# A change to a kernel

A Trainium2 kernel in raw Bass. Each change is traced through the code before it is run; then its result is given, and at the end why.

## The inputs

From the reference program:

~~~python
kernel_name = 'mk_decoder_postln_d1_seqx_r4_83a4ff'
~~~

The reference program's inputs, by name, type and shape:

~~~text
x: float32 [32, 256, 256]
ctx_1024: float32 [32, 120, 256]
L0_attn_basis: float32 [256, 256]
L0_attn_q_coeffs: float32 [64, 256]
L0_attn_k_coeffs: float32 [64, 256]
L0_attn_v_coeffs: float32 [64, 256]
L0_attn_o_coeffs: float32 [64, 256]
L0_attn_decay_logit: float32 []
L0_attn_out_scale: float32 []
L0_xattn_Wq: float32 [256, 256]
L0_xattn_Wk: float32 [256, 256]
L0_xattn_Wv: float32 [256, 256]
L0_xattn_Wcq: float32 [256, 256]
L0_xattn_Wck: float32 [256, 256]
L0_xattn_Wcv: float32 [256, 256]
L0_xattn_gamma: float32 [256]
L0_xattn_beta: float32 [256]
L0_xattn_W1: float32 [256, 256]
L0_xattn_b1: float32 [256]
L0_ffn_router_w: float32 [16, 256]
L0_ffn_router_b: float32 [16]
L0_ffn_w1: float32 [1024, 256]
L0_ffn_b1: float32 [1024]
L0_ffn_w2: float32 [256, 1024]
L0_ffn_b2: float32 [256]
~~~

## The kernel

This version passes the check below. Parts that the changes do not touch are left out, as marked.

~~~python
from contextlib import ExitStack
import concourse.bass as bass
from concourse import mybir
ALU = mybir.AluOpType
ACT = mybir.ActivationFunctionType
AX = mybir.AxisListType
F32 = mybir.dt.float32
F32R = mybir.dt.float32r
BF16 = mybir.dt.bfloat16
P = 128
BIG = 1e30
EPS_BLOCK = 1e-5
EPS_XATTN = 1e-3
# ... lines 14 to 22 left out
def decoder_kernel(nc, x, xT, ctxT, basisT, qcT, kcT, vcT, ocT, decay_logit, out_scale,
                   WqT, WkT, Wv, WcqT, WckT, Wcv, gamma, beta, gammaC, betaC, W1, b1, rwT, rb, w1T, fb1, w2T, fb2, out):
    NB, S, E = x.shape
    SC = ctxT.shape[2]
    KC = E // P
    TC = S // P
    CH = qcT.shape[1]
    FF = w1T.shape[1]
    FC = FF // P
    NBLK = rwT.shape[1]
    BLK = FF // NBLK
    TOPK = NBLK // 4
    assert S == 256 and E == 256 and FC == 8
    SCALE = float(E) ** -0.5
    LAG = max(lag for _, lag in ORDER)
    SENT = 4
    NE = NBLK + SENT
    ctx = ExitStack()
    with ctx:
        def sb(name, shape, dt=F32):
            return ctx.enter_context(nc.sbuf_tensor(name, shape, dt))
        def sem(name):
            return ctx.enter_context(nc.semaphore(name))
        def bank(name):
            return ctx.enter_context(nc.psum_tensor(name, [P, 512], F32))
        pA, pB, pV, pC, pD, pE = (bank(n) for n in ("pA", "pB", "pV", "pC", "pD", "pE"))
        pH = [bank("pH0"), bank("pH1")]
        ident = sb("ident", [P, P])
        ident_bf = sb("ident_bf", [P, P], BF16)
        causal_bf = sb("causal_bf", [P, P], BF16)
        dmask = sb("dmask", [P, 384])
        qkv_w = sb("qkv_w", [P, KC, 3 * CH])
        o_wT = sb("o_wT", [CH, E])
        M_hi, M_lo = sb("M_hi", [P, KC, E], F32R), sb("M_lo", [P, KC, E], F32R)
        Wv_hi, Wv_lo = sb("Wv_hi", [P, KC, E], F32R), sb("Wv_lo", [P, KC, E], F32R)
        McT = sb("McT", [P, KC, E])
        Wcv_sb = sb("Wcv_sb", [P, KC, E])
        W1_hi, W1_lo = sb("W1_hi", [P, KC, E], F32R), sb("W1_lo", [P, KC, E], F32R)
        w1_hi, w1_lo = sb("w1_hi", [P, KC, FF], F32R), sb("w1_lo", [P, KC, FF], F32R)
        w2_hi, w2_lo = sb("w2_hi", [P, FC, E], F32R), sb("w2_lo", [P, FC, E], F32R)
        rw_sb = sb("rw_sb", [P, KC, NBLK])
        rb_row = sb("rb_row", [P, TC, NBLK])
        g_row, be_row = sb("g_row", [P, TC, E]), sb("be_row", [P, TC, E])
        b1_row, b2_row = sb("b1_row", [P, TC, E]), sb("b2_row", [P, TC, E])
        g_col, be_col = sb("g_col", [P, KC]), sb("be_col", [P, KC])
# ... lines 68 to 83 stand in the diff
        qT, kT = sb("qT", [CH, S]), sb("kT", [CH, S])
        v_sb = sb("v_sb", [P, TC, CH])
        dsc = sb("dsc", [P, 384])
# ... lines 87 to 93 stand in the diff
        V = shared(2)
        pr = sb("pr", [P, 384])
        prT = sb("prT", [P, 384])
        nmax, ssum, rsum = sb("nmax", [P, TC]), sb("ssum", [P, TC]), sb("rsum", [P, TC])
        asum = shared(3)
        z2 = shared(8)
        hg = shared(4)
        h = [sb(f"h_{i}", [P, TC, E]) for i in range(2)]
        N_sb = [sb(f"N_sb{i}", [P, KC, SC]) for i in range(2)]
        Vc = [sb(f"Vc{i}", [P, E]) for i in range(2)]
# ... lines 104 to 107 left out
        csum = shared(5)
        z3 = shared(6)
        h2g = shared(7)
        h2 = [sb(f"h2_{i}", [P, TC, E]) for i in range(2)]
        z3T_hi, z3T_lo = sb("z3T_hi", [P, KC, S], F32R), sb("z3T_lo", [P, KC, S], F32R)
        fpre = sb("fpre", [P, TC, E])
        fsum = sb("fsum", [P, TC, E])
        z4 = sb("z4", [P, TC, E])
# ... lines 116 to 122 stand in the diff
        logit = sb("logit", [P, TC, NBLK])
        lmax = sb("lmax", [P, TC])
        prob = sb("prob", [P, TC, NE])
        top8 = sb("top8", [P, TC, 8])
        top4 = sb("top4", [P, TC, 8])
        struck = sb("struck", [P, TC, NE])
        nmask = sb("nmask", [P, TC, NBLK], BF16)
# ... lines 130 to 153 stand in the diff
        s_hhi = [sem(f"s_hid_hi{f}") for f in range(4)]
        s_hlo = [sem(f"s_hid_lo{f}") for f in range(4)]
        s_stat = {k: sem(f"s_stat{k}") for k in LN}
        s_mv = {k: sem(f"s_mv{k}") for k in LN}
        s_ve = {k: sem(f"s_ve{k}") for k in LN}
        s_rstd = {k: sem(f"s_rstd{k}") for k in LN}
        s_ln = {k: sem(f"s_ln{k}") for k in LN}
        def after(eng, which, n):
            if not isinstance(n, int) or n > 0:
                eng.wait_ge(which, n)
        def after_apart(eng, which, n, own):
            if not isinstance(n, int):
                n = eng.snap(n)
                eng.wait_ge(own, 1)
            after(eng, which, n)
        def loads(b, par):
            return 8 * (b - par) + 16
        def run(eng, steps, tail=None):
# ... lines 172 to 181 left out
            with eng.Fori(first, NB - 1, 2) as i:
                turn(i, 0)
# ... lines 184 to 227 stand in the diff
                after(sp, s["qkv_mm"], b - 1)
                sp.dma_start(xT_sb[par][:, :, :], xT[b].rearrange("(k p) t -> p k t", p=P)).then_inc(s_xT[par], 16)
                after(sp, s["ctx_mm"], b - 1)
                sp.dma_start(ctx_sb[par][:, :, :], ctxT[b].rearrange("(k p) t -> p k t", p=P)).then_inc(s_ctx[par], 16)
# ... lines 232 to 240 stand in the diff
                    store(j, (par + lag + 1) % 2)
            first = LAG + 2 + LAG % 2
# ... lines 243 to 246 left out
                turn(i + 1, 1)
            for i in range(NB, NB + lag + 1):
# ... lines 249 to 300 stand in the diff
                after(pool, s_ve[k], b + 1)
                pool.tensor_tensor(rstd[k][:, :], ve[k][:, :], half[:, :], ALU.pow).then_inc(s_rstd[k], 1)
            def affine(z, zg, out_t, s_g, s_b, b):
                pool.tensor_tensor(zg[:, :, :], z[:, :, :], g_row[:, :, :], ALU.mult).then_inc(s_g, 1)
                after(pool, s_g, b + 1)
                pool.tensor_tensor(out_t[:, :, :], zg[:, :, :], be_row[:, :, :], ALU.add).then_inc(s_b, 1)
# ... lines 307 to 314 left out
            def cpv(b, par):
                norm_scale(3, b, eps_xattn)
            def ln3(b, par):
# ... lines 318 to 324 stand in the diff
            def w1(b, par):
                norm_scale(4, b, eps_xattn)
# ... lines 327 to 335 left out
                pool.tensor_tensor(x2b[par][:, :, :], x2[:, :, :], b2_row[:, :, :], ALU.add).then_inc(s["x2b"], 1)
# ... lines 337 to 340 left out
        def _(pe):
            def product(out_ap, terms):
                for n, (lhs, rhs) in enumerate(terms):
                    mm = pe.matmul(out_ap, lhs, rhs, start=(n == 0), stop=(n == len(terms) - 1))
                return mm
            def split(lhs_hi, lhs_lo, rhs_hi, rhs_lo):
# ... lines 347 to 372 stand in the diff
                for c in range(TC):
                    mm = product(pA[:, S + CH * c:S + CH * c + CH],
                                 [(xT_sb[par][:, k, cols(c)], qkv_w[:, k, 2 * CH:3 * CH]) for k in range(KC)])
                mm.then_inc(s["qkv_mm"], 1)
            def sc(b, par):
                after(pe, s["v"], b + 1)
                product(pA[:, 0:256], [(kT[:, P:S], qT[:, :])])
                product(pA[:, 256:384], [(kT[:, 0:P], qT[:, 0:P])]).then_inc(s["sc_mm"], 1)
            def ret_(b, par):
                after(pe, s["dsc"], b + 1)
                pe.matmul(pA[0:CH, 0:S], v_sb[:, 1, :], dsc[:, 0:256], start=True, stop=False)
# ... lines 384 to 394 stand in the diff
                    product(pV[:, SC * c:SC * c + SC],
                            [(McT[:, k, cols(c)], ctx_sb[par][:, k, :]) for k in range(KC)])
                product(pV[0:SC, 256:512], [(ctx_sb[par][:, k, :], Wcv_sb[:, k, :]) for k in range(KC)])\
                    .then_inc(s["ctx_mm"], 1)
            def turned(bank_ap, src):
                for k in range(KC):
                    for c in range(TC):
# ... lines 402 to 411 stand in the diff
                    for k in range(KC):
                        terms += split(M_hi[:, k, cols(c)], M_lo[:, k, cols(c)], x1T_hi[:, k, :], x1T_lo[:, k, :])
# ... lines 414 to 419 stand in the diff
                    terms = []
                    for k in range(KC):
                        terms += split(x1T_hi[:, k, cols(c)], x1T_lo[:, k, cols(c)], Wv_hi[:, k, :], Wv_lo[:, k, :])
                    mm = product(pV[:, cols(c, E)], terms)
                mm.then_inc(s["v_mm"], 1)
            def s_(b, par):
# ... lines 426 to 431 left out
                pe.matmul(pB[:, 256:384], ident_bf[:, :], causal_bf[:, :], start=False, stop=True)\
                    .then_inc(s["s_mm"], 1)
            def pt(b, par):
                after(pe, s["ssum"], b + 1)
                for c in range(3):
                    mm = pe.transpose(pB[:, cols(c)], pr[:, cols(c)], ident[:, :])
                mm.then_inc(s["pt_mm"], 1)
            def pv(b, par):
                after(pe, s["prT"], b + 1)
                after(pe, s["V"], b + 1)
# ... lines 442 to 453 stand in the diff
                mm.then_inc(s["cs_mm"], 1)
            def cpt(b, par):
                after(pe, s["csm"], b + 1)
                for c in range(TC):
                    mm = pe.transpose(pC[0:SC, cols(c)], prc[:, c, :], ident[:, :])
                mm.then_inc(s["cpt_mm"], 1)
            def cpv(b, par):
                after(pe, s["prcT"], b + 1)
                after(pe, s["Vc"], b + 1)
                for c in range(TC):
# ... lines 464 to 473 stand in the diff
                    for k in range(KC):
                        terms += split(z3T_hi[:, k, cols(c)], z3T_lo[:, k, cols(c)], W1_hi[:, k, :], W1_lo[:, k, :])
# ... lines 476 to 485 stand in the diff
                                 [(x2T[:, k, cols(c)], rw_sb[:, k, :]) for k in range(KC)])
                mm.then_inc(s["lg_mm"], 1)
            def mt(b, par):
                after(pe, s["nmask"], b + 1)
                for c in range(TC):
                    mm = pe.transpose(pE[0:NBLK, cols(c, 64)].bitcast(BF16), nmask[:, c, :], ident_bf[:, :])
# ... lines 492 to 497 stand in the diff
                        after(pe, s["ysum"], b)
                    elif f == 1:
# ... lines 500 to 502 left out
                    for n in range(2):
# ... lines 504 to 508 left out
                        mm = product(pH[f % 2][:, cols(n, S)], terms)
                    mm.then_inc(s_hmm[f], 1)
# ... lines 511 to 516 stand in the diff
                        terms += split(hid_hi[:, k, cols(c)], hid_lo[:, k, cols(c)], w2_hi[:, k, :], w2_lo[:, k, :])
                    for n, (lhs, rhs) in enumerate(terms):
                        if n == 18 and c == 0:
                            after(pe, s_hlo[3], b + 1)
                        mm = pe.matmul(pH[0][:, cols(c, E)], lhs, rhs, start=(n == 0), stop=(n == len(terms) - 1))
                    if c == TC - 1:
                        mm.then_inc(s["y_mm"], 1)
# ... lines 524 to 526 left out
                         h0=hidden(0), h1=hidden(1), h2=hidden(2), h3=hidden(3), y0=output(0), y1=output(1)))
        def flat(t):
# ... lines 529 to 563 stand in the diff
                after(act, s["x1Tl"], b + 1)
                act.activation(flat(x1T), pB[:, :], ACT.Copy).then_inc(s["x1T"], 1)
# ... lines 566 to 592 left out
                copy(prcT[0:SC, :], pC[0:SC, 0:S], s["cpt_mm"], b + 1, s["prcT"])
            def z3t(b, par):
# ... lines 595 to 601 stand in the diff
                after(act, s["struck"], b)
                for c in range(TC):
                    a = act.activation(prob[:, c, 0:NBLK], logit[:, c, :], ACT.Exp, bias=lmax[:, c:c + 1])
                a.then_inc(s["prob"], 1)
# ... lines 606 to 614 left out
                return step
            run(act, dict(qkv=qkv, ret=ret_, ctx=ctx_, x1t=x1t, g=g, v=v, s=s_, pt=pt, zt=zt, cs=cs, cpt=cpt, z3t=z3t,
# ... lines 617 to 657 stand in the diff
            def stats(k, src, s_src, b):
                after(dve, s_src, b + 1)
# ... lines 660 to 666 stand in the diff
            def normed(k, dst, src, b):
                after(dve, s_rstd[k], b + 1)
# ... lines 669 to 671 left out
                t.then_inc(s_ln[k], 1)
            def sc(b, par):
                after(dve, s["sc_mm"], b + 1)
                dve.tensor_tensor(dsc[:, :], pA[:, 0:384], dmask[:, :], ALU.mult).then_inc(s["dsc"], 1)
            def out1(b, par):
                dve.wait_ge(s_x[par], loads(b, par))
                after(dve, s["out1_mm"], b + 1)
                dve.tensor_tensor(flat(x1p), pA[:, :], flat(x_sb[par]), ALU.add).then_inc(s["x1p"], 1)
                stats(1, x1p, s["x1p"], b)
            def ln1(b, par):
# ... lines 682 to 687 stand in the diff
                after(dve, s["s_mm"], b + 1)
                dve.tensor_reduce(nmax[:, 0:1], pB[:, 256:384], AX.X, ALU.max, negate=True)
                dve.tensor_reduce(nmax[:, 1:2], pB[:, 0:256], AX.X, ALU.max, negate=True).then_inc(s["smax"], 1)
            def pv(b, par):
                after(dve, s["ssum"], b + 1)
                dve.reciprocal(rsum[:, :], ssum[:, :]).then_inc(s["rsum"], 1)
# ... lines 694 to 727 left out
                dve.tensor_tensor(flat(fpre), pD[:, :], flat(b1_row), ALU.add).then_inc(s["fpre"], 1)
# ... lines 729 to 748 left out
            def lg(b, par):
                after(dve, s["lg_mm"], b + 1)
                after(dve, s["prob"], b)
                dve.tensor_tensor(flat(logit), pE[:, 0:TC * NBLK], flat(rb_row), ALU.add).then_inc(s["logit"], 1)
# ... lines 753 to 765 stand in the diff
                after(dve, s["struck"], b + 1)
                dve.tensor_scalar(nmask[:, :, :], struck[:, :, 0:NBLK], -1.5, -BIG, ALU.is_gt, ALU.mult)\
                    .then_inc(s["nmask"], 1)
# ... lines 769 to 797 left out
    def flat(a):
        return np.ascontiguousarray(np.asarray(a).reshape(-1))
# ... lines 800 to 821 left out
~~~

## The check

Each version is built for the chip and then run in the instruction-level simulator with its race detector on. The run must end, and the outputs must be finite and agree with the reference within bounds. A version can fail by a data race, a semaphore race, a deadlock, NaN or inf, wrong values, a read of memory that it has not written, or a refusal by the build. The simulator fills memory that was never written with NaN and refuses most reads of bytes that still belong to an earlier tile.

## Change 1, to the kernel above

~~~diff
--- before.py
+++ after.py
@@ -68,16 +68,25 @@
         NX = NBLK + 3
         expand = sb("expand", [NX, FC, P], BF16)
         half, eps_block, eps_xattn = sb("half", [P, TC]), sb("eps_block", [P, TC]), sb("eps_xattn", [P, TC])
-        work = sb("work", [P, 10, 512])
+        work = sb("work", [P, 16, 512])
         def shared(n):
             return work[:, n, :].rearrange("p (a b) -> p a b", a=2)
         big1 = work[:, 0:4, :].rearrange("p n e -> p (n e)").rearrange("p (k f) -> p k f", k=KC)
+        big2 = work[:, 10:14, :].rearrange("p (n t) e -> p n t e", t=2).rearrange("p n t e -> p (n t e)")\
+            .rearrange("p (c e) -> p c e", c=FC)
         raw = {n: shared(4 + i) for i, n in enumerate("abcd")}
+        raw_v, raw_1 = shared(14), shared(15)
         basis_sb, coef = shared(8), shared(9)
         scal = sb("scal", [P, 8])
         be_wide = sb("be_wide", [P, KC, P])
         b1_parts = sb("b1_parts", [1, 3, FF], BF16)
         b1_rest = sb("b1_rest", [1, 2, FF])
+        powers = sb("powers", [P, 3])
+        power_of = sb("power_of", [P, 3])
+        decay_col = sb("decay_col", [P, 3])
+        power_step = sb("power_step", [P, 3], mybir.dt.int32)
+        mirror = sb("mirror", [P, 256])
+        power_dram = nc.dram_tensor("power_dram", (1, 3 * P), F32, kind="Internal")
         x_sb = [sb(f"x_sb{i}", [P, TC, E]) for i in range(2)]
         xT_sb = [sb(f"xT_sb{i}", [P, KC, S]) for i in range(2)]
         ctx_sb = [sb(f"ctx_sb{i}", [P, KC, SC]) for i in range(2)]
@@ -87,7 +96,7 @@
         ret = sb("ret", [CH, S])
         x1p = shared(0)
         x1 = [sb(f"x1_{i}", [P, TC, E]) for i in range(2)]
-        x1c = [sb(f"x1c_{i}", [P, TC, E]) for i in range(2)]
+        x1c = [shared(10 + i) for i in range(2)]
         x1T = sb("x1T", [P, KC, S])
         x1T_hi, x1T_lo = sb("x1T_hi", [P, KC, S], F32R), sb("x1T_lo", [P, KC, S], F32R)
         G = shared(1)
@@ -116,7 +125,7 @@
         z4g, z4b = sb("z4g", [P, TC, E]), shared(9)
         x2p = sb("x2p", [P, TC, E])
         x2 = sb("x2", [P, TC, E])
-        x2b = [sb(f"x2b_{i}", [P, TC, E]) for i in range(2)]
+        x2b = [shared(12 + i) for i in range(2)]
         x2T = sb("x2T", [P, KC, S])
         x2T_hi = [sb(f"x2T_hi{i}", [P, KC, S], F32R) for i in range(2)]
         x2T_lo = [sb(f"x2T_lo{i}", [P, KC, S], F32R) for i in range(2)]
@@ -130,24 +139,28 @@
         maskT = [sb(f"maskT{i}", [NX, S], BF16) for i in range(2)]
         hid_hi, hid_lo = sb("hid_hi", [P, FC, S], F32R), sb("hid_lo", [P, FC, S], F32R)
         ysum = sb("ysum", [P, TC, E])
-        o_sb = [sb(f"o_sb{i}", [P, TC, E]) for i in range(2)]
+        o_sb = [shared(14 + i) for i in range(2)]
         LN = range(1, 7)
         st = {k: sb(f"st{k}", [P, TC, 6]) for k in LN}
         mv = {k: sb(f"mv{k}", [P, TC, 2]) for k in LN}
         ve = {k: sb(f"ve{k}", [P, TC]) for k in LN}
         rstd = {k: sb(f"rstd{k}", [P, TC]) for k in LN}
-        s_ld, s_ld2, s_ld3 = sem("s_ld"), sem("s_ld2"), sem("s_ld3")
-        s_c = {e: sem(f"s_c_{e}") for e in ("pool", "pe", "act", "dve", "dma")}
-        s_chain = sem("s_chain")
+        loaded = {n: sem(f"loaded_{n}") for n in
+                  ("scal", "attn", "M", "Mc", "xattn", "b1", "w1", "w2", "rows")}
+        made = {n: sem(f"made_{n}") for n in
+                ("ident", "expand", "fills", "neg", "raised", "eneg", "decay", "powers", "pow_dma", "dmask",
+                 "attn_mm", "attn_w", "M_mm", "hi", "lo", "Mc_mm", "Mc",
+                 "be_wide", "be_mm", "b1_row", "ffn_hi", "ffn_lo",
+                 "bias_parts", "bias_rows")}
         s_x = [sem(f"s_x{i}") for i in range(2)]
         s_xT = [sem(f"s_xT{i}") for i in range(2)]
         s_ctx = [sem(f"s_ctx{i}") for i in range(2)]
         s_st = [sem(f"s_st{i}") for i in range(2)]
-        names = ("qkv_mm q k v sc_mm dsc ret_mm ret out1_mm x1p "
-                 "ctx_mm N Vc x1t_mm x1T x1Th x1Tl g_mm G v_mm V s_mm smax ssum pt_mm prT rsum pv_mm asum hg h "
+        names = ("qkv_mm v sc_mm dsc ret_mm ret out1_mm x1p "
+                 "ctx_mm Vc x1t_mm x1T x1Th x1Tl g_mm G v_mm V s_mm smax ssum pt_mm prT rsum pv_mm asum hg h "
                  "zt_mm hT cs_mm cmax csm cpt_mm prcT rsumc cpv_mm csum h2g h2 x1c "
                  "z3t_mm z3h z3l w1_mm fpre fsum z4g z4b x2p x2b "
-                 "x2t_mm x2T x2Th x2Tl lg_mm logit lmax prob top8 top4 struck nmask mt_mm maskT "
+                 "x2t_mm x2Th x2Tl lg_mm logit lmax prob top8 top4 struck nmask mt_mm maskT "
                  "y_mm ysum").split()
         s = {n: sem(f"s_{n}") for n in names}
         s_hmm = [sem(f"s_h_mm{f}") for f in range(4)]
@@ -184,44 +197,54 @@
                 turn(i + 1, 1)
             for i in range(NB, NB + LAG):
                 turn(i, i % 2)
-        def half_tile(t, c):
-            return t[:, c, :]
+        def ready(eng, b, *what):
+            if isinstance(b, int) and b == 0:
+                for name, n in what:
+                    eng.wait_ge(made[name], n)
         block = ctx.enter_context(nc.Block())
         @block.sync
         def _(sp):
             def rows(w):
                 return w.rearrange("(k p) n -> p k n", p=P)
-            def fetch(dst, src, landed=s_ld):
-                sp.dma_start(dst, src).then_inc(landed, 16)
-            fetch(basis_sb[:, :, :], rows(basisT))
-            for n, w in enumerate((qcT, kcT, vcT, ocT)):
-                fetch(coef[:, :, n * CH:(n + 1) * CH], rows(w))
-            fetch(scal[:, 0:1], decay_logit.partition_broadcast(P))
-            fetch(scal[:, 1:2], out_scale.partition_broadcast(P))
-            for n, w in zip("abcd", (WqT, WkT, WcqT, WckT)):
-                fetch(raw[n][:, :, :], rows(w))
-            fetch(g_col[:, :], gammaC)
-            fetch(be_col[:, :], betaC)
-            for t in range(TC):
-                fetch(g_row[:, t, :], gamma.partition_broadcast(P))
-                fetch(be_row[:, t, :], beta.partition_broadcast(P))
-                fetch(b1_row[:, t, :], b1.partition_broadcast(P))
-                fetch(b2_row[:, t, :], fb2.partition_broadcast(P))
-                fetch(rb_row[:, t, :], rb.partition_broadcast(P))
-            fetch(Wcv_sb[:, :, :], rows(Wcv))
-            fetch(rw_sb[:, :, :], rows(rwT))
-            fetch(b1_rest[:, 0, :], fb1.rearrange("(o n) -> o n", o=1))
-            fetch(big1[:, :, :], rows(w1T))
-            sp.wait_ge(s_c["pe"], 3)
-            fetch(raw["a"][:, :, :], rows(Wv), s_ld2)
-            fetch(raw["b"][:, :, :], rows(W1), s_ld2)
-            sp.wait_ge(s_c["dve"], 2)
-            fetch(big1[:, :, :].rearrange("p k (c n) -> p (k c) n", n=E), rows(w2T), s_ld3)
-            sp.wait_ge(s_c["dve"], 5)
-            sp.wait_ge(s_c["pool"], 5)
-            for n in range(3):
-                sp.dma_start(expand[NBLK + n:NBLK + n + 1, :, :],
-                             b1_parts[:, n, :].rearrange("o (c m) -> o c m", m=P)).then_inc(s_c["dma"], 16)
+            def fetch(dst, src, group):
+                sp.dma_start(dst, src).then_inc(loaded[group], 16)
+            def first_loads():
+                fetch(scal[:, 0:1], decay_logit.partition_broadcast(P), "scal")
+                fetch(scal[:, 1:2], out_scale.partition_broadcast(P), "scal")
+                fetch(basis_sb[:, :, :], rows(basisT), "attn")
+                for n, w in enumerate((qcT, kcT, vcT, ocT)):
+                    fetch(coef[:, :, n * CH:(n + 1) * CH], rows(w), "attn")
+                load(0, 0)
+                fetch(raw["a"][:, :, :], rows(WqT), "M")
+                fetch(raw["b"][:, :, :], rows(WkT), "M")
+                fetch(raw["c"][:, :, :], rows(WcqT), "Mc")
+                fetch(raw["d"][:, :, :], rows(WckT), "Mc")
+                fetch(Wcv_sb[:, :, :], rows(Wcv), "xattn")
+                fetch(raw_v[:, :, :], rows(Wv), "xattn")
+                fetch(g_col[:, :], gammaC, "xattn")
+                fetch(be_col[:, :], betaC, "xattn")
+                fetch(raw_1[:, :, :], rows(W1), "xattn")
+                for t in range(TC):
+                    fetch(g_row[:, t, :], gamma.partition_broadcast(P), "rows")
+                    fetch(be_row[:, t, :], beta.partition_broadcast(P), "rows")
+                    fetch(b1_row[:, t, :], b1.partition_broadcast(P), "rows")
+                    fetch(b2_row[:, t, :], fb2.partition_broadcast(P), "rows")
+                    fetch(rb_row[:, t, :], rb.partition_broadcast(P), "rows")
+                fetch(rw_sb[:, :, :], rows(rwT), "rows")
+                fetch(b1_rest[:, 0, :], fb1.rearrange("(o n) -> o n", o=1), "b1")
+                fetch(big1[:, :, :], rows(w1T), "w1")
+                fetch(big2, rows(w2T), "w2")
+                sp.wait_ge(made["powers"], 2)
+                line = power_dram.ap()
+                sp.dma_start(line.rearrange("o (p q) -> (o p) q", q=3), powers[:, :]).then_inc(made["pow_dma"], 16)
+                sp.wait_ge(made["pow_dma"], 16)
+                hankel = bass.AP(tensor=line.tensor, offset=0, ap=[[1, P], [1, 256]])
+                sp.dma_start(mirror[:, :], hankel).then_inc(made["pow_dma"], 16)
+                sp.wait_ge(made["bias_parts"], 3)
+                sp.wait_ge(made["expand"], 3)
+                for n in range(3):
+                    sp.dma_start(expand[NBLK + n:NBLK + n + 1, :, :],
+                                 b1_parts[:, n, :].rearrange("o (c m) -> o c m", m=P)).then_inc(made["bias_rows"], 16)
             def load(b, par):
                 after(sp, s["x1p"], b - 1)
                 sp.dma_start(x_sb[par][:, :, :], x[b].rearrange("(t p) e -> p t e", p=P)).then_inc(s_x[par], 16)
@@ -232,9 +255,10 @@
             def store(b, par):
                 after(sp, s_ln[6], b + 1)
                 sp.dma_start(out[b].rearrange("(t p) e -> p t e", p=P), o_sb[par][:, :, :]).then_inc(s_st[par], 16)
+            first_loads()
             lag = dict(ORDER)["ln6"]
             def turn(i, par):
-                if not isinstance(i, int) or i < NB:
+                if not isinstance(i, int) or 0 < i < NB:
                     load(i, par)
                 j = i - lag - 1
                 if not isinstance(j, int) or 0 <= j < NB:
@@ -249,52 +273,48 @@
                 turn(i, i % 2)
             for par in range(2):
                 sp.wait_ge(s_st[par], 16 * (NB // 2))
-        N_LD = 16 * (1 + 4 + 2 + 4 + 2 + 5 * TC + 4)
         @block.gpsimd
         def _(pool):
-            done = s_c["pool"]
-            pool.memset(ident[:, :], 0.0).then_inc(done, 1)
-            pool.memset(causal_bf[:, :], 0.0).then_inc(done, 1)
-            pool.memset(expand[:, :, :], 1.0).then_inc(done, 1)
-            pool.wait_ge(done, 3)
+            pool.memset(scal[:, 2:3], 2.718281828459045).then_inc(made["neg"], 1)
+            pool.iota(power_step[:, :], pattern=[[1, 3]], base=-P, channel_multiplier=3).then_inc(made["raised"], 1)
+            pool.wait_ge(made["raised"], 1)
+            pool.tensor_copy(power_of[:, :], power_step[:, :]).then_inc(made["raised"], 1)
+            pool.wait_ge(loaded["scal"], 32)
+            pool.tensor_scalar(scal[:, 3:4], scal[:, 0:1], -1.0, 0.0, ALU.mult, ALU.add).then_inc(made["neg"], 1)
+            pool.wait_ge(made["neg"], 2)
+            pool.tensor_tensor(scal[:, 4:5], scal[:, 2:3], scal[:, 3:4], ALU.pow).then_inc(made["eneg"], 1)
+            pool.memset(ident[:, :], 0.0).then_inc(made["ident"], 1)
+            pool.wait_ge(made["ident"], 1)
             pool.affine_select(out=ident[:, :], in_=ident[:, :], compare_op=ALU.not_equal, fill=1.0, base=0,
-                               pattern=[[-1, P]], channel_multiplier=1).then_inc(done, 1)
+                               pattern=[[-1, P]], channel_multiplier=1).then_inc(made["ident"], 1)
+            pool.wait_ge(made["decay"], 2)
+            pool.tensor_tensor(powers[:, :], decay_col[:, :], power_of[:, :], ALU.pow).then_inc(made["powers"], 1)
+            pool.wait_ge(made["powers"], 1)
+            pool.affine_select(out=powers[:, :], in_=powers[:, :], compare_op=ALU.is_ge, fill=0.0, base=-P,
+                               pattern=[[1, 3]], channel_multiplier=3).then_inc(made["powers"], 1)
+            pool.memset(half[:, :], -0.5).then_inc(made["fills"], 1)
+            pool.memset(eps_block[:, :], EPS_BLOCK).then_inc(made["fills"], 1)
+            pool.memset(eps_xattn[:, :], EPS_XATTN).then_inc(made["fills"], 1)
+            pool.memset(causal_bf[:, :], 0.0).then_inc(made["ident"], 1)
+            pool.wait_ge(made["ident"], 3)
             pool.affine_select(out=causal_bf[:, :], in_=causal_bf[:, :], compare_op=ALU.is_ge, fill=-BIG, base=0,
-                               pattern=[[-1, P]], channel_multiplier=1).then_inc(done, 1)
+                               pattern=[[-1, P]], channel_multiplier=1).then_inc(made["ident"], 1)
+            pool.tensor_copy(ident_bf[:, :], ident[:, :]).then_inc(made["ident"], 1)
             ex = expand[0:NBLK, :, :]
-            pool.wait_ge(done, 5)
+            pool.memset(expand[:, :, :], 1.0).then_inc(made["expand"], 1)
+            pool.wait_ge(made["expand"], 1)
             pool.affine_select(out=ex, in_=ex, compare_op=ALU.is_ge, fill=0.0, base=0,
-                               pattern=[[P, FC], [1, P]], channel_multiplier=-BLK).then_inc(done, 1)
-            pool.wait_ge(done, 6)
+                               pattern=[[P, FC], [1, P]], channel_multiplier=-BLK).then_inc(made["expand"], 1)
+            pool.wait_ge(made["expand"], 2)
             pool.affine_select(out=ex, in_=ex, compare_op=ALU.is_ge, fill=0.0, base=BLK - 1,
-                               pattern=[[-P, FC], [-1, P]], channel_multiplier=BLK).then_inc(done, 1)
-            pool.tensor_copy(ident_bf[:, :], ident[:, :]).then_inc(done, 1)
-            pool.memset(half[:, :], -0.5).then_inc(done, 1)
+                               pattern=[[-P, FC], [-1, P]], channel_multiplier=BLK).then_inc(made["expand"], 1)
             for par in range(2):
-                pool.memset(maskT[par][:, :], 1.0).then_inc(done, 1)
-            pool.memset(prob[:, :, :], -1.0).then_inc(done, 1)
-            pool.memset(top4[:, :, :], -1.0).then_inc(done, 1)
-            steps = x2p[:, :, :].rearrange("p t e -> p (t e)")[:, 0:384].bitcast(mybir.dt.int32)
-            pool.iota(steps[:, 0:256], pattern=[[-1, 256]], base=P - 1, channel_multiplier=1).then_inc(done, 1)
-            pool.iota(steps[:, 256:384], pattern=[[-1, P]], base=-1, channel_multiplier=1).then_inc(done, 1)
-            pool.memset(scal[:, 2:3], 2.718281828459045).then_inc(done, 1)
-            pool.memset(eps_block[:, :], EPS_BLOCK).then_inc(done, 1)
-            pool.memset(eps_xattn[:, :], EPS_XATTN).then_inc(done, 1)
-            pool.wait_ge(s_ld, N_LD)
-            pool.wait_ge(done, 18)
-            pool.tensor_scalar(scal[:, 3:4], scal[:, 0:1], -1.0, 0.0, ALU.mult, ALU.add).then_inc(done, 1)
-            raised = x2[:, :, :].rearrange("p t e -> p (t e)")[:, 0:384]
-            pool.tensor_copy(raised, steps).then_inc(done, 1)
-            pool.wait_ge(done, 20)
-            pool.tensor_tensor(scal[:, 4:5], scal[:, 2:3], scal[:, 3:4], ALU.pow).then_inc(done, 1)
-            pool.wait_ge(s_c["dve"], 6)
-            pool.tensor_tensor(dmask[:, :], fpre[:, :, :].rearrange("p t e -> p (t e)")[:, 0:384],
-                               fsum[:, :, :].rearrange("p t e -> p (t e)")[:, 0:384], ALU.pow).then_inc(done, 1)
-            pool.wait_ge(done, 22)
-            pool.affine_select(out=dmask[:, 0:256], in_=dmask[:, 0:256], compare_op=ALU.is_ge, fill=0.0, base=P - 1,
-                               pattern=[[-1, 256]], channel_multiplier=1).then_inc(done, 1)
-            pool.affine_select(out=dmask[:, 256:384], in_=dmask[:, 256:384], compare_op=ALU.is_ge, fill=0.0, base=-1,
-                               pattern=[[-1, P]], channel_multiplier=1).then_inc(done, 1)
+                pool.memset(maskT[par][:, :], 1.0).then_inc(made["fills"], 1)
+            pool.memset(prob[:, :, :], -1.0).then_inc(made["fills"], 1)
+            pool.memset(top4[:, :, :], -1.0).then_inc(made["fills"], 1)
+            pool.wait_ge(made["fills"], 3)
+            pool.wait_ge(loaded["rows"], 16 * (5 * TC + 1))
+            own = made["fills"]
             def norm_scale(k, b, eps):
                 after(pool, s_mv[k], b + 1)
                 pool.tensor_tensor(ve[k][:, :], mv[k][:, :, 1], eps[:, :], ALU.add).then_inc(s_ve[k], 1)
@@ -318,7 +338,8 @@
                 after(pool, s_ln[3], b + 1)
                 after(pool, s["fsum"], b - 1)
                 affine(z3, h2g, h2[par], s["h2g"], s["h2"], b)
-                after_apart(pool, s_ln[1], b + 1, done)
+                ready(pool, b, ("ffn_hi", 2), ("ffn_lo", 2))
+                after_apart(pool, s_ln[1], b + 1, own)
                 after(pool, s["x2p"], b - 1)
                 pool.tensor_scalar(x1c[par][:, :, :], x1[par][:, :, :], 1.0, 0.0, ALU.mult, ALU.add)\
                     .then_inc(s["x1c"], 1)
@@ -347,26 +368,28 @@
                 return [(lhs_hi, rhs_hi), (lhs_hi, rhs_lo), (lhs_lo, rhs_hi)]
             def cols(c, n=P):
                 return slice(c * n, (c + 1) * n)
-            done = s_c["pe"]
-            pe.wait_ge(s_ld, N_LD)
+            pe.wait_ge(loaded["attn"], 16 * 5)
             for c in range(KC):
-                product(pA[:, 192 * c:192 * c + 192],
-                        [(basis_sb[:, k, cols(c)], coef[:, k, 0:3 * CH]) for k in range(KC)])
-            product(pB[0:CH, 0:E], [(coef[:, k, 3 * CH:4 * CH], basis_sb[:, k, :]) for k in range(KC)]).then_inc(done, 1)
-            for c in range(KC):
-                mm = product(pC[:, cols(c, E)], [(raw["a"][:, k, cols(c)], raw["b"][:, k, :]) for k in range(KC)])
-            mm.then_inc(done, 1)
-            for c in range(KC):
-                mm = product(pD[:, cols(c, E)], [(raw["d"][:, k, cols(c)], raw["c"][:, k, :]) for k in range(KC)])
-            mm.then_inc(done, 1)
-            pe.wait_ge(s_ld2, 32)
-            pe.wait_ge(s_c["dve"], 1)
-            product(pE[:, 0:E], [(be_wide[:, k, :], raw["b"][:, k, :]) for k in range(KC)]).then_inc(done, 1)
-            pe.wait_ge(s_c["dve"], 10)
-            pe.wait_ge(s_c["act"], 10)
-            pe.wait_ge(s_c["pool"], 24)
-            pe.wait_ge(s_c["dma"], 48)
+                mm = product(pA[:, 192 * c:192 * c + 192],
+                             [(basis_sb[:, k, cols(c)], coef[:, k, 0:3 * CH]) for k in range(KC)])
+            mm.then_inc(made["attn_mm"], 1)
+            product(pB[0:CH, 0:E], [(coef[:, k, 3 * CH:4 * CH], basis_sb[:, k, :]) for k in range(KC)])\
+                .then_inc(made["attn_mm"], 1)
+            def weights():
+                pe.wait_ge(loaded["M"], 32)
+                for c in range(KC):
+                    mm = product(pC[:, cols(c, E)], [(raw["a"][:, k, cols(c)], raw["b"][:, k, :]) for k in range(KC)])
+                mm.then_inc(made["M_mm"], 1)
+                pe.wait_ge(loaded["Mc"], 32)
+                for c in range(KC):
+                    mm = product(pD[:, cols(c, E)], [(raw["d"][:, k, cols(c)], raw["c"][:, k, :]) for k in range(KC)])
+                mm.then_inc(made["Mc_mm"], 1)
+                pe.wait_ge(loaded["xattn"], 80)
+                pe.wait_ge(made["be_wide"], 1)
+                product(pE[:, 0:E], [(be_wide[:, k, :], raw_1[:, k, :]) for k in range(KC)])\
+                    .then_inc(made["be_mm"], 1)
             def qkv(b, par):
+                ready(pe, b, ("attn_w", 1))
                 pe.wait_ge(s_xT[par], loads(b, par))
                 after(pe, s["x1p"], b)
                 product(pA[:, 0:S], [(qkv_w[:, k, 0:2 * CH], xT_sb[par][:, k, :]) for k in range(KC)])
@@ -384,11 +407,17 @@
                 pe.matmul(pA[0:CH, 0:P], v_sb[:, 0, :], dsc[:, 256:384], start=False, stop=True)\
                     .then_inc(s["ret_mm"], 1)
             def out1(b, par):
+                ready(pe, b, ("attn_w", 2))
                 after(pe, s["ret"], b + 1)
                 for c in range(TC):
                     mm = product(pA[:, cols(c, E)], [(ret[:, cols(c)], o_wT[:, :])])
                 mm.then_inc(s["out1_mm"], 1)
+                if isinstance(b, int) and b == 0:
+                    weights()
             def ctx_(b, par):
+                ready(pe, b, ("Mc", 1))
+                if isinstance(b, int) and b == 0:
+                    pe.wait_ge(loaded["xattn"], 80)
                 pe.wait_ge(s_ctx[par], loads(b, par))
                 after(pe, s["V"], b)
                 for c in range(KC):
@@ -402,10 +431,12 @@
                         mm = pe.transpose(bank_ap[:, S * k + P * c:S * k + P * c + P], src[:, c, cols(k)], ident[:, :])
                 return mm
             def x1t(b, par):
+                ready(pe, b, ("ident", 5))
                 after(pe, s_ln[1], b + 1)
                 after(pe, s["asum"], b)
                 turned(pB, x1[par]).then_inc(s["x1t_mm"], 1)
             def g(b, par):
+                ready(pe, b, ("lo", 1))
                 after(pe, s["x1T"], b + 1)
                 for c in range(KC):
                     terms = []
@@ -414,6 +445,7 @@
                     mm = product(pB[:, cols(c, S)], terms)
                 mm.then_inc(s["g_mm"], 1)
             def v(b, par):
+                ready(pe, b, ("lo", 2))
                 after(pe, s["x1Tl"], b + 1)
                 after(pe, s["Vc"], b + 1)
                 for c in range(TC):
@@ -442,12 +474,13 @@
                 product(pB[:, 0:256], [(prT[:, 256:384], V[:, 0, :])])
                 product(pB[:, 256:512], [(prT[:, cols(c)], V[:, c, :]) for c in range(TC)]).then_inc(s["pv_mm"], 1)
             def zt(b, par):
+                ready(pe, b, ("hi", 2))
                 after(pe, s_ln[2], b + 1)
                 after(pe, s["csum"], b)
                 turned(pC, z2).then_inc(s["zt_mm"], 1)
             def cs(b, par):
                 after(pe, s["hT"], b + 1)
-                after(pe, s["N"], b + 1)
+                after(pe, s["Vc"], b + 1)
                 for c in range(TC):
                     mm = product(pC[:, SC * c:SC * c + SC],
                                  [(hT[:, k, cols(c)], N_sb[par][:, k, :]) for k in range(KC)])
@@ -464,10 +497,12 @@
                     mm = product(pC[:, cols(c, E)], [(prcT[0:SC, cols(c)], Vc[par][0:SC, :])])
                 mm.then_inc(s["cpv_mm"], 1)
             def z3t(b, par):
+                ready(pe, b, ("Mc", 1))
                 after(pe, s_ln[3], b + 1)
                 after(pe, s["fpre"], b)
                 turned(pD, z3).then_inc(s["z3t_mm"], 1)
             def w1(b, par):
+                ready(pe, b, ("lo", 4))
                 after(pe, s["z3l"], b + 1)
                 for c in range(TC):
                     terms = []
@@ -476,10 +511,13 @@
                     mm = product(pD[:, cols(c, E)], terms)
                 mm.then_inc(s["w1_mm"], 1)
             def x2t(b, par):
+                ready(pe, b, ("b1_row", 2))
                 after(pe, s_ln[5], b + 1)
                 after(pe, s["maskT"], b)
                 turned(pE, x2).then_inc(s["x2t_mm"], 1)
             def lg(b, par):
+                if isinstance(b, int) and b == 0:
+                    pe.wait_ge(loaded["rows"], 16 * (5 * TC + 1))
                 after(pe, s["x2Tl"], b + 1)
                 for c in range(TC):
                     mm = product(pE[:, NBLK * c:NBLK * c + NBLK],
@@ -492,6 +530,9 @@
                 mm.then_inc(s["mt_mm"], 1)
             def hidden(f):
                 def step(b, par):
+                    ready(pe, b, ("ffn_hi", 1), ("ffn_lo", 1))
+                    if isinstance(b, int) and b == 0:
+                        pe.wait_ge(made["bias_rows"], 48)
                     after(pe, s["maskT"], b + 1)
                     after(pe, s["x2Tl"], b + 1)
                     if f == 0:
@@ -511,6 +552,7 @@
                 return step
             def output(c):
                 def step(b, par):
+                    ready(pe, b, ("ffn_hi", 2), ("ffn_lo", 2))
                     after(pe, s_hlo[2], b + 1)
                     terms = []
                     for k in range(FC):
@@ -529,35 +571,44 @@
             return t[:, :, :].rearrange("p a b -> p (a b)")
         @block.scalar
         def _(act):
-            done = s_c["act"]
-            act.wait_ge(s_c["pe"], 1)
-            act.activation(flat(qkv_w), pA[:, 0:384], ACT.Copy).then_inc(done, 1)
-            act.activation(o_wT[:, :], pB[0:CH, 0:E], ACT.Copy, scale=scal[0:CH, 1:2]).then_inc(done, 1)
-            act.wait_ge(s_c["pe"], 2)
-            act.activation(flat(M_hi), pC[:, :], ACT.Copy, scale=SCALE).then_inc(done, 1)
-            act.wait_ge(s_c["pe"], 3)
-            act.activation(flat(McT), pD[:, :], ACT.Copy, scale=SCALE).then_inc(done, 1)
-            act.activation(flat(w1_hi), flat(big1), ACT.Copy).then_inc(done, 1)
-            act.wait_ge(s_ld2, 32)
-            act.activation(flat(Wv_hi), flat(raw["a"]), ACT.Copy).then_inc(done, 1)
-            for k in range(KC):
-                act.activation(W1_hi[:, k, :], raw["b"][:, k, :], ACT.Copy, scale=g_col[:, k:k + 1]).then_inc(done, 1)
-            act.wait_ge(s_ld3, 16)
-            act.wait_ge(done, 5)
-            act.activation(flat(w2_hi), flat(big1), ACT.Copy).then_inc(done, 1)
-            act.activation(flat(z4), pC[:, :], ACT.Copy, scale=SCALE).then_inc(done, 1)
+            act.wait_ge(made["attn_mm"], 1)
+            act.activation(flat(qkv_w), pA[:, 0:384], ACT.Copy).then_inc(made["attn_w"], 1)
+            act.wait_ge(made["attn_mm"], 2)
+            act.wait_ge(loaded["scal"], 32)
+            act.activation(o_wT[:, :], pB[0:CH, 0:E], ACT.Copy, scale=scal[0:CH, 1:2]).then_inc(made["attn_w"], 1)
+            def weights():
+                act.wait_ge(made["M_mm"], 1)
+                act.activation(flat(M_hi), pC[:, :], ACT.Copy, scale=SCALE).then_inc(made["hi"], 1)
+                act.activation(flat(z4), pC[:, :], ACT.Copy, scale=SCALE).then_inc(made["hi"], 1)
+                act.wait_ge(made["Mc_mm"], 1)
+                act.activation(flat(McT), pD[:, :], ACT.Copy, scale=SCALE).then_inc(made["Mc"], 1)
+                act.wait_ge(loaded["xattn"], 80)
+                act.activation(flat(Wv_hi), flat(raw_v), ACT.Copy).then_inc(made["hi"], 1)
+                for k in range(KC):
+                    act.activation(W1_hi[:, k, :], raw_1[:, k, :], ACT.Copy, scale=g_col[:, k:k + 1])\
+                        .then_inc(made["hi"], 1)
+            def ffn_weights():
+                act.wait_ge(loaded["w1"], 16)
+                act.activation(flat(w1_hi), flat(big1), ACT.Copy).then_inc(made["ffn_hi"], 1)
+                act.wait_ge(loaded["w2"], 16)
+                act.activation(flat(w2_hi), flat(big2), ACT.Copy).then_inc(made["ffn_hi"], 1)
             def copy(dst, src, after_sem, n, done_sem):
                 after(act, after_sem, n)
                 act.activation(dst, src, ACT.Copy).then_inc(done_sem, 1)
             def qkv(b, par):
-                copy(qT[:, :], pA[0:CH, 0:S], s["qkv_mm"], b + 1, s["q"])
-                act.activation(kT[:, :], pA[CH:2 * CH, 0:S], ACT.Copy).then_inc(s["k"], 1)
+                after(act, s["qkv_mm"], b + 1)
+                act.activation(qT[:, :], pA[0:CH, 0:S], ACT.Copy)
+                act.activation(kT[:, :], pA[CH:2 * CH, 0:S], ACT.Copy)
                 act.activation(flat(v_sb), pA[:, S:S + TC * CH], ACT.Copy).then_inc(s["v"], 1)
             def ret_(b, par):
                 copy(ret[:, :], pA[0:CH, 0:S], s["ret_mm"], b + 1, s["ret"])
+                if isinstance(b, int) and b == 0:
+                    weights()
+                    ffn_weights()
             def ctx_(b, par):
                 after(act, s["cpv_mm"], b - 1)
-                copy(flat(N_sb[par]), pV[:, 0:KC * SC], s["ctx_mm"], b + 1, s["N"])
+                after(act, s["ctx_mm"], b + 1)
+                act.activation(flat(N_sb[par]), pV[:, 0:KC * SC], ACT.Copy)
                 act.activation(Vc[par][0:SC, :], pV[0:SC, 256:512], ACT.Copy).then_inc(s["Vc"], 1)
             def x1t(b, par):
                 copy(flat(x1T_hi), pB[:, :], s["x1t_mm"], b + 1, s["x1Th"])
@@ -595,7 +646,8 @@
                 copy(flat(z3T_hi), pD[:, :], s["z3t_mm"], b + 1, s["z3h"])
             def x2t(b, par):
                 after(act, s_hmm[3], b - 1)
-                copy(flat(x2T), pE[:, :], s["x2t_mm"], b + 1, s["x2T"])
+                after(act, s["x2t_mm"], b + 1)
+                act.activation(flat(x2T), pE[:, :], ACT.Copy)
                 act.activation(flat(x2T_hi[par]), pE[:, :], ACT.Copy).then_inc(s["x2Th"], 1)
             def lg(b, par):
                 after(act, s["lmax"], b + 1)
@@ -617,41 +669,58 @@
                           x2t=x2t, lg=lg, mt=mt, h0=hidden(0), h1=hidden(1), h2=hidden(2), h3=hidden(3)))
         @block.vector
         def _(dve):
-            done = s_c["dve"]
-            dve.wait_ge(s_ld, N_LD)
-            for k in range(KC):
-                t = dve.tensor_scalar(be_wide[:, k, :], g_row[:, 0, 0:P], 0.0, be_col[:, k:k + 1], ALU.mult, ALU.add)
-            t.then_inc(done, 1)
-            dve.wait_ge(s_c["act"], 5)
-            dve.tensor_tensor(flat(w1_lo), flat(big1), flat(w1_hi).bitcast(F32), ALU.subtract).then_inc(done, 1)
-            dve.tensor_copy(b1_parts[:, 0, :], b1_rest[:, 0, :]).then_inc(s_chain, 1)
-            dve.wait_ge(s_chain, 1)
-            dve.tensor_tensor(b1_rest[:, 1, :], b1_rest[:, 0, :], b1_parts[:, 0, :], ALU.subtract).then_inc(done, 1)
-            dve.wait_ge(done, 3)
-            dve.tensor_copy(b1_parts[:, 1, :], b1_rest[:, 1, :]).then_inc(done, 1)
-            dve.wait_ge(done, 4)
-            dve.tensor_tensor(b1_parts[:, 2, :], b1_rest[:, 1, :], b1_parts[:, 1, :], ALU.subtract).then_inc(done, 1)
-            dve.wait_ge(s_c["pool"], 21)
-            dve.tensor_scalar(scal[:, 5:6], scal[:, 4:5], 1.0, None, ALU.add).then_inc(s_chain, 1)
-            dve.wait_ge(s_chain, 2)
-            dve.reciprocal(scal[:, 6:7], scal[:, 5:6]).then_inc(s_chain, 1)
-            dve.tensor_scalar(flat(fsum)[:, 0:384], flat(x2)[:, 0:384], 0.0, None, ALU.max).then_inc(s_chain, 1)
-            dve.wait_ge(s_chain, 4)
-            dve.tensor_scalar(flat(fpre)[:, 0:384], flat(fsum)[:, 0:384], 0.0, scal[:, 6:7], ALU.mult, ALU.add)\
-                .then_inc(done, 1)
-            dve.wait_ge(s_c["act"], 8)
-            dve.tensor_tensor(flat(Wv_lo), flat(raw["a"]), flat(Wv_hi).bitcast(F32), ALU.subtract).then_inc(done, 1)
-            for k in range(KC):
-                t = dve.scalar_tensor_tensor(W1_lo[:, k, :], raw["b"][:, k, :], g_col[:, k:k + 1],
-                                             W1_hi[:, k, :].bitcast(F32), ALU.mult, ALU.subtract)
-            dve.wait_ge(s_c["pe"], 4)
-            for c in range(TC):
-                t = dve.tensor_tensor(b1_row[:, c, :], pE[:, 0:E], b1_row[:, c, :], ALU.add)
-            t.then_inc(done, 1)
-            dve.wait_ge(s_c["act"], 10)
-            dve.tensor_tensor(flat(w2_lo), flat(big1), flat(w2_hi).bitcast(F32), ALU.subtract).then_inc(done, 1)
-            dve.tensor_tensor(flat(M_lo), flat(z4), flat(M_hi).bitcast(F32), ALU.subtract).then_inc(done, 1)
-            dve.wait_ge(s_c["pool"], 24)
+            dve.wait_ge(made["eneg"], 1)
+            dve.tensor_scalar(scal[:, 5:6], scal[:, 4:5], 1.0, None, ALU.add).then_inc(made["decay"], 1)
+            dve.wait_ge(made["decay"], 1)
+            dve.reciprocal(scal[:, 6:7], scal[:, 5:6]).then_inc(made["neg"], 1)
+            dve.wait_ge(made["neg"], 3)
+            dve.wait_ge(made["raised"], 2)
+            dve.tensor_scalar(decay_col[:, :], power_of[:, :], 0.0, scal[:, 6:7], ALU.mult, ALU.add)\
+                .then_inc(made["decay"], 1)
+            dve.wait_ge(made["pow_dma"], 32)
+            dve.tensor_copy(dmask[:, 0:256], mirror[:, ::-1]).then_inc(made["dmask"], 1)
+            dve.tensor_copy(dmask[:, 256:384], mirror[:, P - 1::-1]).then_inc(made["dmask"], 1)
+            own = made["dmask"]
+            def weights():
+                dve.wait_ge(loaded["xattn"], 80)
+                dve.wait_ge(loaded["rows"], 16 * (5 * TC + 1))
+                for k in range(KC):
+                    t = dve.tensor_scalar(be_wide[:, k, :], g_row[:, 0, 0:P], 0.0, be_col[:, k:k + 1],
+                                          ALU.mult, ALU.add)
+                t.then_inc(made["be_wide"], 1)
+                dve.wait_ge(made["hi"], 2)
+                dve.tensor_tensor(flat(M_lo), flat(z4), flat(M_hi).bitcast(F32), ALU.subtract)\
+                    .then_inc(made["lo"], 1)
+                dve.wait_ge(made["hi"], 3)
+                dve.tensor_tensor(flat(Wv_lo), flat(raw_v), flat(Wv_hi).bitcast(F32), ALU.subtract)\
+                    .then_inc(made["lo"], 1)
+                dve.wait_ge(made["hi"], 5)
+                for k in range(KC):
+                    dve.scalar_tensor_tensor(W1_lo[:, k, :], raw_1[:, k, :], g_col[:, k:k + 1],
+                                             W1_hi[:, k, :].bitcast(F32), ALU.mult, ALU.subtract)\
+                        .then_inc(made["lo"], 1)
+                dve.wait_ge(made["be_mm"], 1)
+                for c in range(TC):
+                    dve.tensor_tensor(b1_row[:, c, :], pE[:, 0:E], b1_row[:, c, :], ALU.add)\
+                        .then_inc(made["b1_row"], 1)
+            def ffn_weights():
+                parts = made["bias_parts"]
+                dve.wait_ge(loaded["b1"], 16)
+                dve.tensor_copy(b1_parts[:, 0, :], b1_rest[:, 0, :]).then_inc(parts, 1)
+                dve.wait_ge(parts, 1)
+                dve.tensor_tensor(b1_rest[:, 1, :], b1_rest[:, 0, :], b1_parts[:, 0, :], ALU.subtract)\
+                    .then_inc(made["b1_row"], 1)
+                dve.wait_ge(made["b1_row"], 3)
+                dve.tensor_copy(b1_parts[:, 1, :], b1_rest[:, 1, :]).then_inc(parts, 1)
+                dve.wait_ge(parts, 2)
+                dve.tensor_tensor(b1_parts[:, 2, :], b1_rest[:, 1, :], b1_parts[:, 1, :], ALU.subtract)\
+                    .then_inc(parts, 1)
+                dve.wait_ge(made["ffn_hi"], 1)
+                dve.tensor_tensor(flat(w1_lo), flat(big1), flat(w1_hi).bitcast(F32), ALU.subtract)\
+                    .then_inc(made["ffn_lo"], 1)
+                dve.wait_ge(made["ffn_hi"], 2)
+                dve.tensor_tensor(flat(w2_lo), flat(big2), flat(w2_hi).bitcast(F32), ALU.subtract)\
+                    .then_inc(made["ffn_lo"], 1)
             def rest(lo, bank_t, hi, s_hi, b, s_lo):
                 after(dve, s_hi, b + 1)
                 dve.tensor_tensor(flat(lo), bank_t[:, :], flat(hi).bitcast(F32), ALU.subtract).then_inc(s_lo, 1)
@@ -660,7 +729,7 @@
                 for c in range(TC):
                     t = dve.bn_stats(st[k][:, c, :], src[:, c, :])
                 t.then_inc(s_stat[k], 1)
-                after_apart(dve, s_stat[k], b + 1, done)
+                after_apart(dve, s_stat[k], b + 1, own)
                 for c in range(TC):
                     t = dve.bn_aggr(mv[k][:, c, :], st[k][:, c, :])
                 t.then_inc(s_mv[k], 1)
@@ -682,6 +751,9 @@
                 after(dve, s["x1c"], b - 1)
                 after(dve, s["asum"], b - 1)
                 normed(1, x1[par], x1p, b)
+                if isinstance(b, int) and b == 0:
+                    weights()
+                    ffn_weights()
             def x1t(b, par):
                 rest(x1T_lo, pB, x1T_hi, s["x1Th"], b, s["x1Tl"])
             def s_(b, par):
@@ -753,13 +825,13 @@
                 after(dve, s["logit"], b + 1)
                 dve.tensor_reduce(lmax[:, :], logit[:, :, :], AX.X, ALU.max, negate=True).then_inc(s["lmax"], 1)
             def mt(b, par):
-                after_apart(dve, s["prob"], b + 1, done)
+                after_apart(dve, s["prob"], b + 1, own)
                 for c in range(TC):
                     t = dve.max(top8[:, c, :], prob[:, c, 0:NBLK])
                 t.then_inc(s["top8"], 1)
                 after(dve, s["top8"], b + 1)
                 dve.tensor_copy(top4[:, :, 0:TOPK], top8[:, :, 0:TOPK]).then_inc(s["top4"], 1)
-                after_apart(dve, s["top4"], b + 1, done)
+                after_apart(dve, s["top4"], b + 1, own)
                 for c in range(TC):
                     t = dve.match_replace(struck[:, c, :], top4[:, c, :], prob[:, c, :], -2.0)
                 t.then_inc(s["struck"], 1)
~~~

### Trace

1. Hunks in order.
- `work` grows from 10 to 16 slots of 512 fp32. `big2` covers slots 10-13, `raw_v` slot 14, `raw_1` slot 15. `powers`, `mirror` and `power_dram` are new.
- `x1c` moves to slots 10-11, `x2b` to 12-13, `o_sb` to 14-15.
- Semaphores: `loaded[...]` and `made[...]` replace `s_ld*`, `s_c` and `s_chain`. `q`, `k`, `N` and `x2T` are dropped.
- `ready` waits only for the integer b == 0.
- SP: all loads go into `first_loads`, with `load(0, 0)` inside it. The w1 fetch no longer stands before a general barrier.
- Pool: setup is reordered and the decay powers are made as [P, 3]. `norm_scale` etc. follow.
- PE, ACT, DVE: `weights()` and `ffn_weights()` now run inside batch 0: PE after `out1`, ACT after `ret_`, DVE after `ln1`.
- `after_apart` gets a new `own`.

2. Space. `work` gains 6 × 512 × 4 = 12288 bytes per partition. `x1c`, `x2b` and `o_sb` give back six buffers of 2 × 256 × 4 = 2048, also 12288. The new small tiles add about 1 KiB for `mirror` and a few dozen bytes. The total cannot be formed from the printed lines, and the growth is small.

3. Decay chain.
- Pool memsets `scal[:, 2:3]` (neg 1) and iota raises `raised` to 1. The copy raises it to 2.
- After `loaded["scal"]` reaches 32, the negation makes neg 2. Pool waits for 2, then makes `eneg`.
- DVE adds 1 (decay 1), waits, takes the reciprocal (neg 3), waits, and writes `decay_col` (decay 2).
- Pool raises to the power (powers 1), waits, and selects in place (powers 2).
- Can the third neg increment, from DVE, meet Pool's wait for 2? It comes after `eneg`, which Pool raises only after that wait, so it cannot.
- The values: element 3p+q of the line has exponent 3p+q-128, and is zero when negative. `mirror[p, j]` = line[p+j]. Reversed over 256, column t gives p+255-t-128 = p+127-t, the exponent of the removed `base=P - 1` iota. `P - 1::-1` gives p+127-t-128 = p-1-t, the removed second iota. The Hankel read reaches 127+255 = 382, inside 384 elements. Values agree.

4. DRAM round trip. SP writes the line, waits for `pow_dma` 16, reads it back, and DVE waits for 32. The Trainium skill's DMA page says a dependent DMA must wait for the first one's full completion count, and `sp.wait_ge(made["pow_dma"], 16)` does that.

5. Dropped ACT semaphores. `qT`, `kT` and `v_sb` are three ACT writes with one increment on the last. PE `sc` waits for `v`. The PSUM page calls the ScalarE queue strict FIFO, and an increment on an engine instruction fires at its completion. `cs` likewise takes `Vc` for `N_sb`. No fault is seen here.

6. Slots 10-15. Pool writes `x1c[0]` over `big2` behind `ready(pool, b, ("ffn_hi", 2), ("ffn_lo", 2))`, after both readers of `big2`. `x1c[1]` and `x2b` come later on Pool. `o_sb` over `raw_v` and `raw_1` is written at ln6, downstream of products that wait for `lo` 4; PE's reading of `raw_1` precedes `b1_row`. The new slots are guarded.

7. Slots 0-3, the staging area `big1`. Who else uses these bytes? `x1p = shared(0)`, `G = shared(1)`, `V = shared(2)`, `asum = shared(3)`. Before the change PE's entry to batch 0 waited for `s_c["dve"]` 10 and `s_c["act"]` 10, so every reading of `big1` was over before any batch product. That barrier is gone. What stands in its place for each of the four?
- `G`, `V`, `asum`: they are downstream of `x1Tl`, which DVE produces in `x1t(0)`, queued after `ln1(0)` and hence after `ffn_weights()`. `w1_lo` therefore comes first, and it waited for ACT's `ffn_hi` 1. These close.
- `x1p`: its writer is DVE `out1(0)`, which is placed before `ln1(0)`. This one stays open.

8. Trace of slot 0 in batch 0.
- SP issues `fetch(big1[:, :, :], rows(w1T), "w1")` with no wait ahead of it. The DMA writes work slots 0-3; slot 0 is the first 512 columns of k = 0.
- DVE `out1(0)`: `dve.wait_ge(s_x[par], loads(b, par))` with 16, and `out1_mm` 1. It then writes `flat(x1p)`, slot 0, 512 elements.
- PE `out1(0)` waits for `attn_w` 2 and `ret` 1. `ret` comes from `ret_mm`, that from `dsc`, that from `sc_mm`, `v`, `qkv_mm` and `s_xT`. DVE's earlier waits are `eneg`, `raised`, `pow_dma` 32 and so on. None of these is `loaded["w1"]`.
- Does `pow_dma` order it? SP issues that DMA after the w1 fetch, both on all 16 SDMA engines, and the DMA page says each engine's increment lands only after every earlier write from that engine. So the w1 write and the `x1p` write are ordered.

9. Readers of slot 0.
- ACT `ffn_weights()` runs after `ret_(0)` and `weights()`: it waits for `M_mm`, `Mc_mm`, `xattn` and `w1` 16, none raised from DVE's `x1p`. So its reading of `big1` and DVE's `x1p` write are unordered.
- DVE reads `flat(big1)` for `w1_lo` in `ffn_weights()`, after `ln1(0)`, so after its own `x1p` write in program order. The DMA landed first, so slot 0 then holds `x1p` instead of weights, and `w1_lo` is wrong. No arrival order rescues both uses.

10. Other places, briefly.
- `weights()` on PE waits for `be_wide`, made in DVE `ln1(0)`, whose inputs need only `out1_mm` and Pool: no cycle if `out1` and `ln1` stand in one turn.
- SP cannot load batch 1 until `bias_parts` 3, also from DVE after `ln1(0)`. If `ORDER` put `ln1` a turn later than `sc`, DVE would wait for ever in `sc(1)`; `ORDER` is left out, so nothing is claimed.
- `b1_row` reaches 2 in `weights()` and 3 in `ffn_weights()`, all on DVE, so the wait for 3 is met by one sequence.

11. Weighing. The slot 0 conflict is certain on every schedule: an ACT read of `big1` stands against DVE's batch 0 write of `x1p`, with no semaphore path between. The race detector is expected to report it while batch 0 starts, ahead of any comparison of values. Wrong values would follow from the same overlap; a hang depends on unseen lines. The forecast is a data race.

Verdict before the run: it fails with a data race (chance of passing: 4 in 100).

### Result

The version failed with a data race.

~~~text
RaceCondition: Single-core race (core 0)
READ(dmask) without proper synchronization with prior op WRITE(dmask) which is DVE instruction #4, but this READ is only synchronized with DVE instructions through #3.
Prior Instruction I-3135 : DVE TensorCopy wait:S[made_pow_dma]>=32 out=[dt.float32@dmask_set:[[384, 128], [1, 256]]] in=[dt.float32@mirror_set+255:[[256, 128], [-1, 256]]]  update:S[made_dmask]++1
Current Instruction I-3138 : DVE TensorTensor wait:S[s_sc_mm]>=1 out=[dt.float32@dsc_set:[[384, 128], [1, 384]]] in=[dt.float32@pA_set:[[512, 128], [1, 384]], dt.float32@dmask_set:[[384, 128], [1, 384]]] op=AluOpType.mult  update:S[s_dsc]++1
~~~

## Trying a fix

The message sets DVE instruction 4, the copy into `dmask[:, 0:256]`, against the multiply in DVE `sc(0)`, which reads all of `dmask` but is synchronized with DVE only through 3. Both copies raise `made["dmask"]`, to 1 and 2. Between them and the first `dsc` write nothing waits for that count; `s["sc_mm"]` comes from PE work that does not depend on it. Change 1 moved the last `dmask` writes from Pool to DVE and removed the closing `dve.wait_ge(s_c["pool"], 24)`. A wait for 2 at the reader covers both copies. Steps 8 and 9 name a second missing order: `x1p` in slot 0 is written while `big1` is live. A wait on `w1` consumers before `out1(0)` would be circular, since ACT reaches them through PE `weights()`. Slot 8 holds `basis_sb`, which is spent by then, so exchanging `x1p` with `z2`, written much later, supplies the order without space.

~~~diff
--- before.py
+++ after.py
@@ -95,5 +95,5 @@
         dsc = sb("dsc", [P, 384])
         ret = sb("ret", [CH, S])
-        x1p = shared(0)
+        x1p = shared(8)
         x1 = [sb(f"x1_{i}", [P, TC, E]) for i in range(2)]
         x1c = [shared(10 + i) for i in range(2)]
@@ -106,5 +106,5 @@
         nmax, ssum, rsum = sb("nmax", [P, TC]), sb("ssum", [P, TC]), sb("rsum", [P, TC])
         asum = shared(3)
-        z2 = shared(8)
+        z2 = shared(0)
         hg = shared(4)
         h = [sb(f"h_{i}", [P, TC, E]) for i in range(2)]
@@ -741,4 +741,5 @@
                 t.then_inc(s_ln[k], 1)
             def sc(b, par):
+                ready(dve, b, ("dmask", 2))
                 after(dve, s["sc_mm"], b + 1)
                 dve.tensor_tensor(dsc[:, :], pA[:, 0:384], dmask[:, :], ALU.mult).then_inc(s["dsc"], 1)
~~~

The wait for 2 covers both `dmask` copies. `x1p` now follows `out1_mm`, which PE raises after its `basis_sb` products. `z2` depends on the `x1Tl` path, which DVE reaches after `ffn_weights()`, so `big1` is spent. Space is unchanged. The risk lies in the left-out `ORDER`: SP holds batch 1 until `bias_parts` 3, and PE `ctx_` needs `weights()`. Another race or a hang may have been hidden, but the printed waits favour passing. Chance of passing: 76 in 100.

The patched version passed the check.

The pass confirms that the `dmask` wait cures the reported race; the patched version was not run on a chip. No part of the change is given up. The same wait could stand after the two copies. The `x1p`/`z2` exchange was never run without the wait, so it is not proven alone; its "written much later" rests on the left-out writer of `z2`.

"would be circular" is false: ACT reaches `ffn_hi` 1 through `M_mm` and `Mc_mm`, which PE raises after its own `out1(0)` and before waiting for `be_wide`. DVE could wait for it and make `w1_lo` before its `out1(0)`.

## Why change 1 failed

The rule, from the Trainium skill's Vector page: program order on DVE does not by itself make a read after a write safe. Before the change Pool made `dmask`, so DVE's last setup wait on Pool's count protected the reader.

Harm to a chip from this pair is unclear: the page measured stale reads in adjacent operations and says one intervening DVE operation removes them. The second copy stands between the first and the multiply. No DVE operation stands between the second copy and the multiply, and that pair was not run on a chip.

The trace in hindsight. The forecast was right, but by a wrong cause: steps 7 to 9 blame `big1` against `x1p`, while step 3 checked the values of `dmask` and not its reader in `sc`. The `big1` overlap stands in the printed code, unreported by the failing run; the patched version lacks it, with `x1p` in slot 8.

Step 10 is false: "whose inputs need only `out1_mm` and Pool"; `be_wide` also waits for `loaded["xattn"]` 80 and `loaded["rows"]`.

Step 10's hang doubt rested on the left-out `ORDER`; the patched version keeps those waits and ran to the end.

To carry over. When a change moves the making of a constant onto the engine that reads it, check that the engine, before the first read, waits for its own increment or for one that can only follow it, or makes an explicit drain, since queue order on DVE does not cover a read after a write.
